# A change to a kernel

A Trainium2 kernel in raw Bass. Each change is traced through the code before it is run; then its result is given, and at the end why.

## The inputs

From the reference program:

~~~python
kernel_name = 'mk_gnn_preln_d4_gnn_r32_57c94d'
~~~

The reference program's inputs, by name, type and shape:

~~~text
x: float32 [3125, 64]
src: int32 [50000]
dst: int32 [50000]
edge_attr_16: float32 [50000, 16]
edge_attr_3: float32 [50000, 3]
edge_weight: float32 [50000]
L0_gnn_We: float32 [16, 64]
L0_gnn_be: float32 [64]
L0_gnn_W1: float32 [64, 64]
L0_gnn_b1: float32 [64]
L0_gnn_W2: float32 [64, 64]
L0_gnn_b2: float32 [64]
L2_gnn_W_node: float32 [3, 64, 64]
L2_gnn_W_e1: float32 [3, 3, 64]
L2_gnn_b_e1: float32 [3, 64]
L2_gnn_W_e2: float32 [3, 64, 64]
L2_gnn_b_e2: float32 [3, 64]
L2_gnn_Wa1: float32 [3, 131, 64]
L2_gnn_ba1: float32 [3, 64]
L2_gnn_Wa2: float32 [3, 64, 1]
L2_gnn_ba2: float32 [3, 1]
L2_gnn_bias: float32 [3, 64]
L2_gnn_ln_g: float32 [3, 64]
L2_gnn_ln_b: float32 [3, 64]
L3_gnn_W: float32 [64, 128]
L3_gnn_bn_gamma: float32 [64]
L3_gnn_bn_beta: float32 [64]
L3_gnn_bn_mean: float32 [64]
L3_gnn_bn_var: float32 [64]
~~~

## The kernel

This version passes the check below. Parts that the changes do not touch are left out, as marked.

~~~python
from contextlib import ExitStack
import concourse.bass as bass
from concourse import mybir
F32 = mybir.dt.float32
BF16 = mybir.dt.bfloat16
F16 = mybir.dt.float16
I16 = mybir.dt.int16
I32 = mybir.dt.int32
ALU = mybir.AluOpType
ACT = mybir.ActivationFunctionType
AX_X = mybir.AxisListType.X
N, E, D = 3125, 50000, 64
LO, HI = 125, 25
EP, EJ = 125, 400
DA, DB = 16, 3
T = 416
K = 4
U = 8
CH = 4
UC = U // CH
CT = K * UC
BODY = K * U
NB = T // BODY
assert NB * BODY == T and T >= E // 128 + HI
R = 4
STEPS, ALPHA = 10, 0.1
LAYERS = 3
LN_EPS = 1e-5
C = 24
C_ATT3, C_ONE, C_W, C_KEY, C_OTHER = DA, DA + DB, DA + DB + 1, DA + DB + 2, DA + DB + 3
C2, C2_KEY, C2_OTHER = 4, 0, 1
SG = 8
G2 = EJ // SG // 2
ROUND = 12582912.0
CB = 4
CG = -(-HI // CB)
CW = CB * LO
BINS = HI * CG
PER2 = 11
PER_U = (5, 6)
PER_BODY = PER2 * U // 2
STEPS_D = NB * PER_BODY
TABLE_W = 576
assert STEPS_D >= T - 1 + BINS - HI and STEPS_D <= TABLE_W and HI - (CG - 1) * CB == 1
EV = 2
EO = 4
DB0 = 6
NR = 8
GROUPS = (3, 3, 3, 3, 2, 3)
NG = len(GROUPS)
GROUP_AT = [NR + sum(GROUPS[:g]) for g in range(NG)]
assert NR + sum(GROUPS) == HI and GROUPS[-1] * CW <= HI * D
LATE_G = min(g for g in range(NG) if GROUP_AT[g] + GROUPS[g] > (CG - 2) * CB)
TURN_BANK = (6, 7, 5)
assert NR <= (CG - 2) * CB
GR, GC, GP = 4, EJ // 4, 32
CHUNKS = [4] + [8] * 12
CHUNK_AT = [sum(CHUNKS[:c]) for c in range(len(CHUNKS))]
NC_ = len(CHUNKS)
CR = max(CHUNKS)
assert sum(CHUNKS) == GC and GR * CHUNKS[0] == 2 * SG and CR * GR == 2 * 2 * SG
JR = 8
EP_L0, EP_L2, EP_L3 = 0, 1, 1 + LAYERS
AB, AP, MW = 7, 68, 96
assert (AB - 1) * AP + MW <= 512 and 4 * AB >= HI and AP > D
ACC_LAST = (HI - 1) // AB * 512 + (HI - 1) % AB * AP
PB = 5
NP = HI // PB
def gnn_kernel(nc, x, src, dst, edge_attr_16, edge_attr_3, edge_weight,
               We, be, W1, b1, W2, b2,
               W_node, W_e1, b_e1, W_e2, b_e2, Wa1, ba1, Wa2, ba2, bias2, ln_g, ln_b,
               W3, bn_gamma, bn_beta, bn_mean, bn_var, out):
    with ExitStack() as ctx:
        def sb(name, shape, dt=F32):
            return ctx.enter_context(nc.sbuf_tensor(name, shape, dt))
        def sem(name):
            return ctx.enter_context(nc.semaphore(name))
        rows_dst = nc.dram_tensor("rows_dst", [128 * T, C], F32).ap()
        rows_src = nc.dram_tensor("rows_src", [128 * T, C2], F32).ap()
        dense = nc.dram_tensor("dense", [CG, 128, HI, CW], F32).ap()
        table = nc.dram_tensor("table", [N, D], F32).ap()
        table2 = nc.dram_tensor("table2", [N, 2 * D], F32).ap()
        pair_rows = nc.dram_tensor("pair_rows", [GR, GC, EP], F16).ap()
        dst_rows = nc.dram_tensor("dst_rows", [GR, GC, EP], F16).ap()
        steps_of = nc.dram_tensor("steps_of", [3, BINS + 1], F32).ap()
        starts = nc.dram_tensor("starts", [2, HI], F32).ap()
        iota_row = sb("iota_row", [128, 128])
        iota_row_b = sb("iota_row_b", [128, 128], BF16)
        iota_col_h = sb("iota_col_h", [128, CW], F16)
        iota_p = sb("iota_p", [128, 1])
        ident = sb("ident", [128, 128])
        ident_b = sb("ident_b", [128, 128], BF16)
        p32 = sb("p32", [128, 1])
        g_of = sb("g_of", [128, 1])
        ones_b = sb("ones_b", [128, EJ], BF16)
        zeros = sb("zeros", [128, CW])
        zeros_b = sb("zeros_b", [128, 512], BF16)
        acc_at = sb("acc_at", [1, 2, T], I32)
        tab_at = sb("tab_at", [1, 2, T], I32)
        lo_src = sb("lo_src", [EP, EJ])
        dst_f = sb("dst_f", [EP, EJ])
        pos_src = sb("pos_src", [EP, EJ], I32)
        stage = sb("stage", [EP, 2, SG, C])
        stage_at = sb("stage_at", [EP, 2, SG], I32)
        xs = sb("xs", [LO, HI, D])
        nodes = sb("nodes", [128, 5, HI * D])
        hs, hs2, fs, t1, t2 = (nodes[0:LO, i, :].rearrange("p (h d) -> p h d", h=HI) for i in range(5))
        spare = nodes[:].rearrange("p i c -> p (i c)")
        src_one = spare[0:EP, 0:EJ * HI // 2].bitcast(BF16).rearrange("p (j s) -> p j s", j=EJ)
        spare_at = EJ * HI // 2
        prod = spare[0:EP, spare_at:spare_at + GR * CR * HI].rearrange("p (j s) -> p j s", s=HI)
        spare_at += GR * CR * HI
        junk = spare[0:EP, spare_at:spare_at + JR * 63].bitcast(F16).rearrange("p (k e) -> p k e", k=JR)[:, :, 0:EP]
        spare_at += JR * 63
        turned_keys = spare[0:GC, spare_at:spare_at + GR * EP].bitcast(F16).rearrange("p (s c) -> p s c", s=2)
        spare_at += GR * EP
        iota_d, iota_g, same_d, earlier_g = (spare[:, spare_at + 128 * i:spare_at + 128 * (i + 1)] for i in range(4))
        assert spare_at + 4 * 128 <= 5 * HI * D
        mean = sb("mean", [LO, HI])
        var = sb("var", [LO, HI])
        rstd = sb("rstd", [LO, HI])
# ... lines 122 to 150 left out
        WORDS = 35700
        arena = sb("arena", [128, WORDS])
        used = [0]
        def carve(shape, dt=F32):
            n = 1
            for d in shape[1:]:
                n *= d
            w = -(-n // 2) if dt in (BF16, F16) else n
            assert used[0] + w <= WORDS, (used[0], w)
            a = arena[0:shape[0], used[0]:used[0] + w]
            used[0] += w
            if dt != F32:
                a = a.bitcast(dt)[:, 0:n]
            if len(shape) > 2:
                names = "abcd"[:len(shape) - 1]
                a = a.rearrange(f"p ({' '.join(names)}) -> p {' '.join(names)}",
                                **{x: d for x, d in zip(names, shape[1:])})
            return a
        TABLES = 4 * TABLE_W + BINS + 1
        KEEP_FROM = WORDS - TABLES - HI * (CG * CB)
        used[0] = KEEP_FROM
        assert KEEP_FROM % 4 == 0 and TABLE_W % 4 == 0 and PER_BODY % 4 == 0
        bank_of = carve([1, TABLE_W], I32)
        need = carve([1, TABLE_W], I32)
        tile_of = carve([1, TABLE_W], I32)
        key_of = carve([1, TABLE_W], I32)
        bin_end = carve([1, BINS], I32)
        used[0] = WORDS - HI * (CG * CB)
        deg_parts = carve([128, HI, CG * CB])
        used[0] = 0
        key = carve([EP, 2, EJ])
        lo = carve([EP, 2, EJ])
        hi = carve([EP, 2, EJ])
        ta = carve([EP, 2, EJ])
        pair = carve([EP, EJ])
        hib = carve([EP, 2, EJ], BF16)
        in_tile = ta[:, 1, :]
        pos = hi[:, 0, :]
        pos_dst = carve([EP, EJ], I32)
        iota_t = carve([128, TABLE_W])
        bin_col = carve([128, 10])
        start_col = carve([128, 2])
        bin_end_f = carve([1, BINS])
        tables_from = used[0]
        begun = carve([128, 2, TABLE_W])
        bin_of = carve([1, TABLE_W])
        turn_of = carve([1, TABLE_W])
        used[0] = tables_from
        earlier = carve([128, HI, GC + 1])
        looked = carve([128, 2, HI, CR])
        dst_in = carve([128, 2, CR * EP], F16)
        tri = carve([EP, EP], F16)
        d_before = carve([HI, 128])
        all_d = carve([HI, 128])
        here = carve([128, HI])
        total = carve([128, HI])
        below = carve([128, HI])
# ... lines 208 to 215 left out
        d_start = carve([128, 1])
        base = carve([128, 2, HI])
        bin_from = carve([HI, CG])
        bin_to = carve([HI, CG])
# ... lines 220 to 223 left out
        zero = carve([1, 1])
        wgt = carve([EP, EJ])
        at3 = carve([EP, EJ, DB])
        key_i = carve([EP, 2, EJ], I32)
        pair_in = carve([EP, 2, GR, CR * EP], F16)
        dst_oneT = carve([128, 2, CR * EP])
        fill = carve([128, T // 8, C])
        fill2 = carve([128, T // 4, C2])
        at16 = carve([EP, EJ, DA])
        dst_one = carve([EP, 2, GC, GP], BF16)
        assert used[0] <= KEEP_FROM, (used[0], KEEP_FROM)
# ... lines 235 to 280 left out
        ps = ctx.enter_context(nc.psum_tensor("ps", [128, 8, 512], F32))
        flat = ps[:].rearrange("p b c -> p (b c)")
        TURN_AT = 6 * 512
        def projected(q, width):
            return flat[0:LO, q % 2 * 1536:q % 2 * 1536 + PB * 256].rearrange("p (k c) -> p k c", k=PB)[:, :, 0:width]
        def mlp_out(i):
            return ps[0:LO, 2 + i % 2 * 3, 0:PB * D].rearrange("p (k d) -> p k d", k=PB)
        FB = HI // AB
        acc_full = ps[0:LO, 0:FB, 0:AB * AP].rearrange("p g (b c) -> p g b c", b=AB)
        acc_rest = ps[0:LO, FB, 0:(HI - FB * AB) * AP].rearrange("p (b c) -> p b c", c=AP)
        def in_full(a):
            return a[:, 0:FB * AB].rearrange("p (g b) d -> p g b d", g=FB)
        def in_rest(a):
            return a[:, FB * AB:HI]
        def lin(u):
            return ps[:, 4 + u % 2, 0:K * D].rearrange("p (k d) -> p k d", k=K)
        LT = 3 * D
        local_ps = ps[:, 4:6, 0:2 * LT].rearrange("p q (k s d) -> p q k s d", k=2, s=3)
        edge_ps = ps[:, 4:6, 2 * LT:2 * LT + 2 * D].rearrange("p q (k d) -> p q k d", k=2)
        def payT0(v_):
            return ps[0:K * C, 4 + v_ % 2, K * D:K * D + 128]
        def payT_ps(bank):
            return ps[0:K * C, bank, 0:128]
# ... lines 304 to 383 left out
        staged = sem("staged")
        scattered = [sem("scattered0"), sem("scattered1")]
# ... lines 386 to 409 left out
        def layer_loads(l):
            a = [(wn[:], W_node[l]), (wa1[:, 0, :], Wa1[l, D:2 * D]), (wa1[:, 1, :], Wa1[l, 0:D]),
                 (we2[0:D, 0:D], W_e2[l]), (we2[D:2 * D, D:2 * D], W_e2[l]),
                 (wa2r[:], Wa2[l].rearrange("c o -> (c o)").partition_broadcast(128)),
                 (ba2c[:], ba2[l].partition_broadcast(128)),
                 (be2r[:], b_e2[l].partition_broadcast(LO))]
            for k in range(K):
                q, f = k // 2, (k % 2) * D
                r, o = C * k + C_ATT3, C * k + C_ONE
                a += [(wz[r:r + DB, k, :], Wa1[l, 2 * D:2 * D + DB]), (wz[o:o + 1, k, :], ba1[l].unsqueeze(0)),
                      (wt[r:r + DB, q, f:f + D], W_e1[l]), (wt[o:o + 1, q, f:f + D], b_e1[l].unsqueeze(0))]
            return a
        LW = 8 + 4 * K
        def norm_loads(l):
            return [(biasr[:], bias2[l].partition_broadcast(LO)), (lngr[:], ln_g[l].partition_broadcast(LO)),
                    (lnbr[:], ln_b[l].partition_broadcast(LO))]
        def hold(eng, semaphore, value):
            eng.wait_ge(semaphore, value)
            eng.sem_inc(held, 1)
        def load_values(eng, at_, lowest, highest):
            _, values = nc.values_load_multi_w_load_instructions(
                at_, engines=(eng.engine,), min_val=lowest, max_val=highest, skip_runtime_bounds_check_because=
                "the tables are worked out from counts of edges, and every entry is within its bounds by construction")
            return values
        def load_counts(eng, at_, lowest, highest):
            _, values = nc.values_load_multi_w_load_instructions(at_, engines=(eng.engine,), min_val=lowest, max_val=highest)
            return values
        def first_step(u):
            return u // 2 * PER2 + u % 2 * PER_U[0]
        def fours(eng, tables):
            held_values = {}
            def fetch(i, u):
                lo_, hi_ = first_step(u) // 4, (first_step(u) + PER_U[u % 2] - 1) // 4
                for q in range(lo_, hi_ + 1):
                    if u == 0 or q > (first_step(u) - 1) // 4:
                        for name, (table_, lowest, highest) in tables.items():
                            values = load_values(eng, table_[0:1, bass.ds(i * PER_BODY + 4 * q, 4)], lowest, highest)
                            for k in range(4):
                                held_values[name, 4 * q + k] = values[k]
            return held_values, fetch
        def over_units(ops, turn):
            for u in range(U):
                turn(0, u, min(u, 2), True)
            with ops.Fori(1, NB - 1) as i:
                for u in range(U):
                    turn(i, u, 2, True)
            for u in range(U):
                turn(NB - 1, u, 2, u + 1 < U)
        def of(array, v):
            return array[:, v % R]
        block = ctx.enter_context(nc.Block())
        @block.sync
        def _(sp):
            sp.dma_start(key_i[:, 1, :], dst.rearrange("(p j) -> p j", p=EP)).then_inc(loaded0, 16)
            sp.dma_start(key_i[:, 0, :], src.rearrange("(p j) -> p j", p=EP)).then_inc(loaded0, 16)
            for to, frm in loads:
                sp.dma_start(to, frm).then_inc(loaded, 16)
            sp.dma_start(wgt, edge_weight.rearrange("(p j) -> p j", p=EP)).then_inc(at_loaded, 16)
            sp.wait_ge(keys_copied, 2)
            for s, to in enumerate((pair_rows, dst_rows)):
# ... lines 470 to 472 left out
            def load_pairs(c):
                r0, n = CHUNK_AT[c], CHUNKS[c]
                sp.dma_start(pair_in[:, c % 2, :, 0:n * EP],
                             pair_rows[:, r0:r0 + n, :].rearrange("g r e -> g (r e)").partition_broadcast(EP)).then_inc(pair_loaded[c % 2], 16)
            def load_dsts(m):
                r0, n = CHUNK_AT[m % NC_], CHUNKS[m % NC_]
                for g in range(GR):
                    sp.dma_start(dst_in[GP * g:GP * (g + 1), m % 2, 0:n * EP],
                                 dst_rows[g, r0:r0 + n, :].rearrange("r e -> (r e)").partition_broadcast(GP)).then_inc(dst_loaded[m % 2], 16)
# ... lines 482 to 484 left out
            sp.wait_ge(consts, 2)
            by_part = rows_dst.rearrange("(p t) c -> p t c", p=128)
            for i in range(8):
                n = T // 8
                sp.dma_start(by_part[:, i * n:(i + 1) * n, :], fill).then_inc(filled, 16)
            sp.dma_start(at16, edge_attr_16.rearrange("(p j) c -> p j c", p=EP)).then_inc(at16_loaded, 16)
            sp.dma_start(at3, edge_attr_3.rearrange("(p j) c -> p j c", p=EP)).then_inc(at_loaded, 16)
            for c in range(2, NC_):
                sp.wait_ge(compared, GR * sum(CHUNKS[0:c - 1]))
# ... lines 494 to 519 left out
            def write_projected(to, frm, ph):
                for i in range(NP):
                    sp.wait_ge(proj_read, ph * NP + (i + 2))
                    bl = slice(i * PB, (i + 1) * PB)
                    for p in (slice(0, 112), slice(112, LO)):
                        sp.dma_start(to[p, bl], frm[p, bl]).then_inc(table_in, 16)
            def write_table(to, frm, n):
                sp.wait_ge(node_ready, n + 1)
                for p in (slice(0, 112), slice(112, LO)):
                    sp.dma_start(to[p], frm[p]).then_inc(table_in, 16)
            def stream(ep, frm, to):
                view = frm.rearrange("(p t) c -> p t c", p=128)
                with sp.Fori(0, NB) as i:
                    m = ep * NB + i
                    for c in range(CH):
                        sp.wait_ge(slots_free, m * U + (c + 1) * UC)
                        sp.dma_start(to[:, c, :, :], view[:, bass.ds(i * BODY + c * CT, CT), :]).then_inc(pay_in[c], 16)
            table_sb = table.rearrange("(p h) d -> p h d", p=LO)
            table2_sb = table2.rearrange("(p h) d -> p h d", p=LO)
            write_table(table_sb, hs[:], EP_L0)
            for h in range(2):
                sp.wait_ge(scattered[h], 16 * SG * G2)
            sp.wait_ge(blk_ready, 1)
            quarter = T // 4
            for i in range(4):
                ts = slice(i * quarter, (i + 1) * quarter)
                sp.dma_start(all_rows[:, ts, :], by_part[:, ts, :]).then_inc(all_in, 16)
            stream(EP_L0, rows_dst, pay)
            sp.wait_ge(acc_done, 1)
            for g in range(EO):
# ... lines 550 to 554 left out
            with sp.Fori(0, STEPS) as s:
                with sp.Fori(0, CG - 1) as c:
                    for g in range(NG):
                        sp.wait_ge(slot_used, (s * (CG - 1) + c) * NG + (g + 1))
                        if g == NG - 1:
                            sp.wait_ge(last_slot_free, 1)
                        sp.dma_start(slots[g], dense[bass.ds(c, 1), :, GROUP_AT[g]:GROUP_AT[g] + GROUPS[g], :].rearrange(
                            "o p b w -> (o p) b w")).then_inc(slot_in[g], 16)
            for l in range(LAYERS):
# ... lines 564 to 567 left out
                for to, frm in norm_loads(l):
                    sp.dma_start(to, frm).then_inc(norm_w, 16)
                write_projected(table2_sb, tab2, l + 1)
                stream(l + EP_L2, rows_dst, pay)
            write_projected(table_sb, t1[:], LAYERS + 1)
            for h in range(2):
                sp.wait_ge(scattered[h], 2 * 16 * SG * G2)
            stream(EP_L3, rows_src, pay2)
            sp.wait_ge(node_ready, EP_L3 + 2)
            sp.dma_start(out.rearrange("(p h) d -> p h d", p=LO), xs[:]).then_inc(out_done, 16)
            sp.wait_ge(out_done, 16)
        @block.gpsimd
        def _(pool):
            nc.gpsimd.iota(iota_row[:], [[1, 128]], base=0, channel_multiplier=0, allow_small_or_imprecise_dtypes=True)
            nc.gpsimd.iota(iota_p[:], [[0, 1]], base=0, channel_multiplier=1, allow_small_or_imprecise_dtypes=True)
            nc.gpsimd.iota(iota_t, [[1, TABLE_W]], base=0, channel_multiplier=0, allow_small_or_imprecise_dtypes=True)
            nc.gpsimd.iota(iota_d, [[0, GR], [1, GP]], base=0, channel_multiplier=0, allow_small_or_imprecise_dtypes=True)
            nc.gpsimd.iota(iota_g, [[1, GR], [0, GP]], base=0, channel_multiplier=0, allow_small_or_imprecise_dtypes=True)
            nc.gpsimd.memset(earlier[:, :, 0:1], 0.0)
            nc.gpsimd.memset(one_each[:], 1.0)
            nc.gpsimd.memset(all_d[:], 1.0)
            nc.gpsimd.memset(zero[:], 0.0)
            nc.gpsimd.memset(bin_col[:], 0.0)
            pool.drain()
            pool.sem_inc(consts, 1)
            nc.gpsimd.memset(stage[:, :, :, 0:C_ONE], 0.0)
            nc.gpsimd.memset(stage[:, :, :, C_ONE:C_ONE + 1], 1.0)
            nc.gpsimd.memset(stage[:, :, :, C_ONE + 1:C], 0.0)
            nc.gpsimd.memset(wl0[:], 0.0)
            nc.gpsimd.memset(wz[:], 0.0)
            nc.gpsimd.memset(wt[:], 0.0)
            nc.gpsimd.memset(we2[:], 0.0)
            nc.gpsimd.memset(floors[:, 0:LAYERS - 1], 0.0)
            nc.gpsimd.memset(floors[:, LAYERS - 1:LAYERS], -3.0e38)
            nc.gpsimd.memset(fill[:, :, 0:C_KEY], 0.0)
            nc.gpsimd.memset(fill[:, :, C_KEY:C_KEY + 1], -1.0)
            nc.gpsimd.memset(fill[:, :, C_KEY + 1:C], 0.0)
            nc.gpsimd.memset(fill2[:, :, C2_KEY:C2_KEY + 1], -1.0)
            nc.gpsimd.memset(fill2[:, :, C2_KEY + 1:C2], 0.0)
            pool.drain()
            pool.sem_inc(consts, 1)
            def scatter(n, to, copies, places, width, other=None):
                def prepare(i, h, wait):
                    js = bass.ds((i * 2 + h) * SG, SG)
                    if wait:
                        hold(pool, scattered[h], (i + n * G2) * (16 * SG))
                    for lo_c, hi_c, part in copies:
                        if hi_c is None and lo_c == other:
                            nc.gpsimd.tensor_copy(stage[:, h, :, lo_c].bitcast(I32), part[:, js])
                        elif hi_c is None:
                            nc.gpsimd.tensor_copy(stage[:, h, :, lo_c], part[:, js])
                        else:
                            nc.gpsimd.tensor_copy(stage[:, h, :, lo_c:hi_c], part[:, js, 0:hi_c - lo_c])
                    nc.gpsimd.tensor_copy(stage_at[:, h, :], places[:, js]).then_inc(staged, 1)
                def send(h, columns):
                    for j in columns:
                        nc.gpsimd.indirect_dma_start(
                            to, bass.IndirectOffsetOnAxis(ap=stage_at[:, h, j:j + 1], axis=0),
                            stage[:, h, j, 0:width], None).then_inc(scattered[h], 16)
                def two_groups(i, first, last):
                    for h in range(2):
                        hold(pool, staged, (i + n * G2) * 2 + (h + 1))
                        send(h, range(SG // 2))
                        if h == 0:
                            prepare(i, 1, not first)
                        elif not last:
                            prepare(i + 1, 0, True)
                        send(h, range(SG // 2, SG))
                prepare(0, 0, n > 0)
                two_groups(0, n == 0, False)
                with pool.Fori(1, G2 - 1) as i:
                    two_groups(i, False, False)
                two_groups(G2 - 1, False, True)
            def scatter_dst():
                for q in range(2 * G2):
                    h, j0 = q % 2, q * SG
                    pool.wait_ge(staged, q + 1)
                    pool.wait_ge(placed, next(c for c in range(NC_) if j0 + SG <= GR * (CHUNK_AT[c] + CHUNKS[c])) + 1)
                    for j in range(SG):
                        nc.gpsimd.indirect_dma_start(
                            rows_dst, bass.IndirectOffsetOnAxis(ap=pos_dst[:, j0 + j:j0 + j + 1], axis=0),
                            stage[:, h, j, :], None).then_inc(scattered[h], 16)
            def gather(ep, p, c_other, frm, width):
                hold(pool, table_in, 32 * (NP * ep + 1))
                with pool.Fori(0, NB) as i:
                    m = ep * NB + i
                    for c in range(CH):
                        pool.wait_ge(pay_in[c], 16 * (m + 1))
                        hold(pool, slots_free, m * U + (c + 1) * UC)
                        for u in range(c * U // CH, (c + 1) * U // CH):
                            for k in range(K):
                                j = (u * K + k) % CT
                                nc.gpsimd.indirect_dma_start(
                                    rows[:, u, k, 0:width], None, frm,
                                    bass.IndirectOffsetOnAxis(ap=p[:, c, j, c_other:c_other + 1].bitcast(I32), axis=0)).then_inc(gathered[u], 16)
            pool.wait_ge(filled, 16 * 8)
            scatter_dst()
            gather(EP_L0, pay, C_OTHER, table, D)
            pool.wait_ge(src_filled, 16 * 4)
            pool.wait_ge(made_rows, 1)
            pool.wait_ge(placed, 2 * NC_)
            scatter(1, rows_src, [(C2_KEY, None, lo_src[:]), (C2_OTHER, None, dst_f[:])], pos_src[:], C2, C2_OTHER)
            for l in range(LAYERS):
                gather(l + EP_L2, pay, C_OTHER, table2, 2 * D)
            gather(EP_L3, pay2, C2_OTHER, table, D)
        @block.vector
        def _(v):
            done = [0]
            def link(ins):
                done[0] += 1
                ins.then_inc(dve_step, 1)
                v.wait_ge(dve_step, done[0])
            def steps(loop, count, index):
                start, n = done[0], [0]
                def link_in(ins):
                    n[0] += 1
                    ins.then_inc(dve_step, 1)
                    v.wait_ge(dve_step, index * count + (start + n[0]))
                return link_in
            def over_d(a):
                return a.unsqueeze(2).to_broadcast([LO, HI, D])
            def over_hi(a):
                return a.unsqueeze(1).to_broadcast([LO, HI, D])
            sqrts = [0]
            def layer_norm(link, frm, to, tmp, n):
                link(nc.vector.tensor_reduce(mean[:], frm, AX_X, ALU.add))
                link(nc.vector.tensor_scalar(mean[:], mean[:], 1.0 / D, None, ALU.mult))
                link(nc.vector.tensor_tensor(to, frm, over_d(mean[:]), ALU.subtract))
                link(nc.vector.tensor_tensor(tmp, to, to, ALU.mult))
                link(nc.vector.tensor_reduce(var[:], tmp, AX_X, ALU.add))
                nc.vector.tensor_scalar(var[:], var[:], 1.0 / D, LN_EPS, ALU.mult, ALU.add).then_inc(sqrt_in, 1)
                v.wait_ge(sqrt_out, n + 1)
                link(nc.vector.reciprocal(rstd[:], rstd[:]))
                link(nc.vector.tensor_tensor(to, to, over_d(rstd[:]), ALU.mult))
            LN_LINKS = 7
# ... lines 703 to 715 left out
            v.wait_ge(loaded0, 16 * 2)
            link(nc.vector.tensor_copy(key, key_i))
            link(nc.vector.tensor_scalar(ta, key, 1.0 / HI, -0.48, ALU.mult, ALU.add))
            link(nc.vector.tensor_scalar(ta, ta, ROUND, None, ALU.add))
            link(nc.vector.tensor_scalar(lo, ta, -ROUND, None, ALU.add))
            link(nc.vector.scalar_tensor_tensor(hi, lo, -float(HI), key, ALU.mult, ALU.add))
            v.sem_inc(lo_ready, 1)
            nc.vector.tensor_copy(hib, hi)
            link(nc.vector.scalar_tensor_tensor(pair, hi[:, 1, :], float(HI), hi[:, 0, :], ALU.mult, ALU.add))
            v.sem_inc(keys_ready, 1)
            for q in range(4):
                js = slice(q * GC, (q + 1) * GC)
                if q >= 2:
                    v.wait_ge(counted, (GC * (q - 1) + 20 * GR - 1) // (20 * GR))
                nc.vector.tensor_tensor(dst_one[:, q % 2], hib[:, 1, js].unsqueeze(2).to_broadcast([EP, GC, GP]),
                                        iota_row_b[0:EP, 0:GP].unsqueeze(1).to_broadcast([EP, GC, GP]), ALU.is_equal)
                nc.vector.tensor_tensor(src_one[:, js, :], hib[:, 0, js].unsqueeze(2).to_broadcast([EP, GC, HI]),
                                        iota_row_b[0:EP, 0:HI].unsqueeze(1).to_broadcast([EP, GC, HI]),
                                        ALU.is_equal).then_inc(ones_made, 1)
# ... lines 735 to 742 left out
            def compare(upto):
                for j in range(done_tiles[0], upto):
                    r, g = divmod(j, GR)
                    c = next(x for x in range(NC_) if r < CHUNK_AT[x] + CHUNKS[x])
                    if r == CHUNK_AT[c] and g == 0:
                        v.wait_ge(pair_loaded[c % 2], 16 * (c // 2 + 1))
                    if j % (JR // 2) == 0 and j >= JR:
                        v.wait_ge(compared, j - JR // 2)
                    at = (r - CHUNK_AT[c]) * EP
                    nc.vector.scalar_tensor_tensor(junk[:, j % JR, :], pair_in[:, c % 2, g, at:at + EP], pair[:, j:j + 1], tri,
                                                   ALU.is_equal, ALU.mult, accum_out=in_tile[:, j:j + 1]).then_inc(compared, 1)
                done_tiles[0] = max(done_tiles[0], upto)
            def whole_tiles(to, count):
                link(nc.vector.tensor_scalar(to, count, 1.0 / 128, 0.5 - 1.0 / 256, ALU.mult, ALU.add))
                link(nc.vector.tensor_scalar(to, to, ROUND, None, ALU.add))
                link(nc.vector.tensor_scalar(to, to, -ROUND, 1.0, ALU.add, ALU.max))
# ... lines 759 to 772 left out
            link(nc.vector.tensor_tensor_scan(ends[:, 1, :], one_each, total, 0.0, ALU.mult, ALU.add))
            link(nc.vector.tensor_tensor(base[:, 0, :], ends[:, 1, :], total, ALU.subtract))
            compare(GR * CHUNKS[0] + 16)
            v.wait_ge(summed, 2)
            nc.vector.tensor_copy(col_sums, s7[:, 2 * HI:4 * HI].rearrange("p (x s) -> p x s", x=2))
            link(nc.vector.tensor_copy(d_start, s7[:, 4 * HI:4 * HI + 1]))
            link(nc.vector.tensor_scalar(row_end_128, d_start, 128.0, None, ALU.mult))
            link(nc.vector.tensor_copy(bin_from, base[0:HI, 0, 0::CB]))
            link(nc.vector.scalar_tensor_tensor(base[:, 0, :], base[:, 0, :], row_end_128[:, 0:1], below, ALU.add, ALU.add))
            def look_up(m):
                c = m % NC_
                r0, n = CHUNK_AT[c], CHUNKS[c]
                if m >= 2:
                    v.wait_ge(looked_up, m - 1)
                v.wait_ge(dst_loaded[m % 2], 16 * GR * (m // 2 + 1))
                nc.vector.tensor_scalar(dst_oneT[:, m % 2, 0:n * EP], dst_in[:, m % 2, 0:n * EP], p32[:, 0:1], None,
                                        ALU.is_equal).then_inc(oneT_ready, 1)
                nc.vector.tensor_tensor(looked[:, m % 2, :, 0:n], earlier[:, :, r0:r0 + n],
                                        base[:, m // NC_, :].unsqueeze(2).to_broadcast([128, HI, n]), ALU.add).then_inc(looked_ready, 1)
            def place(order, to):
                look_up(order * NC_)
                for c in range(NC_):
# ... lines 795 to 799 left out
                    if c + 1 < NC_:
                        look_up(m + 1)
                    js = slice(GR * r0, GR * (r0 + n))
                    v.wait_ge(looked_up, m + 1)
                    found = ps[0:EP, m % 2 * GR:(m % 2 + 1) * GR, 0:n * HI].rearrange("p g (r s) -> p g r s", r=n)
                    mine = src_one[:, js, :].rearrange("p (r g) s -> p g r s", g=GR)
                    kept_ = prod[:, 0:GR * n, :].rearrange("p (g r) s -> p g r s", g=GR)
                    pos_c, tq = pos[:, js], ta[:, 0, js]
                    for g in range(GR):
                        ins = nc.vector.tensor_tensor(kept_[:, g], found[:, g], mine[:, g], ALU.mult)
# ... lines 810 to 815 left out
                    link(nc.vector.scalar_tensor_tensor(pos_c, tq, -128.0, pos_c, ALU.mult, ALU.add))
                    nc.vector.scalar_tensor_tensor(to[:, js], pos_c, float(T), tq, ALU.mult, ALU.add).then_inc(placed, 1)
            place(0, pos_dst)
            whole_tiles(tiles, col_sums[:, 0, :])
# ... lines 820 to 841 left out
            def down(to, frm):
                link(nc.vector.tensor_scalar(to, frm, 1.0 / 128, -(0.5 - 1.0 / 256), ALU.mult, ALU.add))
                link(nc.vector.tensor_scalar(to, to, ROUND, None, ALU.add))
                link(nc.vector.tensor_scalar(to, to, -ROUND, None, ALU.add))
# ... lines 846 to 870 left out
            def step_sums(x):
                return ps[0:1, 2 * x:2 * x + 2, 0:TABLE_W // 2]
# ... lines 873 to 945 left out
            def by_two(a):
                return a.rearrange("p (q k) d -> p q k d", q=2)
            def add_local_rows(m, v_, n1, edge):
                v.wait_ge(lin_ready, m * U + (v_ + 1))
                v.wait_ge(gathered[v_ % U], 16 * K * (m + 1))
                to, at_ = (1, D) if edge else (0, 0)
                sums = by_two(of(s1, v_)[:, to])
                nc.vector.tensor_tensor(sums, local_ps[:, :, :, 0], by_two(rows[:, v_ % U, :, at_:at_ + D]), ALU.add).then_inc(add_a, 1)
                if edge:
                    nc.vector.tensor_tensor(by_two(of(s1, v_)[:, 0]), edge_ps, by_two(rows[:, v_ % U, :, 0:D]), ALU.add)
                v.wait_ge(add_a, n1 + 1)
                nc.vector.tensor_tensor(sums, sums, local_ps[:, :, :, 1], ALU.add).then_inc(add_b, 1)
                v.wait_ge(add_b, n1 + 1)
                nc.vector.tensor_tensor(sums, sums, local_ps[:, :, :, 2], ALU.add).then_inc(sum_ready, 1)
            v.wait_ge(pay_in[0], 16)
            link(nc.vector.memset(msg, 0.0))
            def turn_keys(i, v_):
                v.wait_ge(tr_ready, i * U + (v_ + 1))
                nc.vector.tensor_copy(of(payT, v_), payT0(v_)).then_inc(payT_ready, 1)
# ... lines 965 to 991 left out
            def take_turned(i):
                v.wait_ge(stT_done, i + 1)
                if i >= 2:
                    v.wait_ge(mlp_done, i - 1)
                tp = flat[0:D, TURN_AT:TURN_AT + PB * 128].rearrange("p (k c) -> p k c", k=PB)
                nc.vector.tensor_copy(hT[:, i % 2, :, 0:LO], tp[:, :, 0:LO]).then_inc(hT_ready, 1)
# ... lines 998 to 1024 left out
            def next_h(n, bank, first, count, h, h_next):
                bl = bass.ds(first, count)
                sums = ps[0:LO, bank, 0:count * 2 * D].rearrange("p (k c) -> p k c", k=count)
                v.wait_ge(turned, n + 3)
                nc.vector.tensor_tensor(t2[:, bl, :], h[:, bl, :], sums[:, :, 0:D], ALU.add).then_inc(dve_step, 1)
                v.wait_ge(dve_step, n * 2 + (start + 1))
                nc.vector.tensor_tensor(t2[:, bl, :], t2[:, bl, :], sums[:, :, D:2 * D], ALU.add).then_inc(turned_read, 1)
                v.wait_ge(turned_read, n + 2)
                nc.vector.tensor_tensor(kept_sums[:, 0:count, :], t2[:, bl, :], keep[:, bl].unsqueeze(2).to_broadcast([LO, count, D]),
                                        ALU.mult).then_inc(dve_step, 1)
                v.wait_ge(dve_step, n * 2 + (start + 2))
                nc.vector.tensor_tensor(h_next[:, bl, :], kept_sums[:, 0:count, :], fs[:, bl, :], ALU.add).then_inc(h_ready, 1)
# ... lines 1037 to 1049 left out
            COUNT = 9 + LN_LINKS
            for l in range(LAYERS):
                ln = [0]
                lstart = done[0]
                def lk(ins):
                    ln[0] += 1
                    ins.then_inc(dve_step, 1)
                    v.wait_ge(dve_step, l * COUNT + (lstart + ln[0]))
                v.wait_ge(layer_w, 16 * LW * (l + 1))
                lk(nc.vector.tensor_copy(floor[:], floors[:, bass.ds(l, 1)]))
                v.sem_inc(hs_ready, 1)
                hold(v, table_in, 32 * (NP * l + 1))
# ... lines 1062 to 1076 left out
                def message(m, v_, n1):
                    v.wait_ge(att_ready, n1 + 1)
                    nc.vector.tensor_tensor(of(msg, v_)[:, :, 0:D], of(s1, v_)[:, 0], of(att, v_).unsqueeze(2).to_broadcast([128, K, D]),
                                            ALU.mult).then_inc(msg_ready, 1)
                def turn2(i, u, before, more):
                    m = (l + EP_L2) * NB + i
                    n1 = (l * NB + i) * U + u
                    if before == 0:
                        one_hots(m, u, pay, C_KEY, False, True)
                    if more:
                        one_hots(m, u + 1, pay, C_KEY, False, True)
                    add_local_rows(m, u, n1, True)
                    v.wait_ge(sum_ready, m * U + (u + 1))
# ... lines 1090 to 1129 left out
            def turn3(i, u, before, more):
                m = i + EP_L3 * NB
                if before == 0:
                    one_hots(m, u, pay2, C2_KEY, False, True)
                if more:
                    one_hots(m, u + 1, pay2, C2_KEY, False, True)
                add_local_rows(m, u, (i + LAYERS * NB) * U + u, False)
# ... lines 1137 to 1141 left out
        def _(a):
            def root(to, frm, n):
                a.wait_ge(sqrt_in, n + 1)
                nc.scalar.activation(to, frm, ACT.Sqrt).then_inc(sqrt_out, 1)
            a.sem_inc(slot_used, NG)
            for g in range(EO):
                a.sem_inc(ev_out[g], 16)
            a.wait_ge(dve_consts, 1)
            for s in range(2):
                a.wait_ge(keys_turned, s + 1)
                nc.scalar.copy(turned_keys[:, s, :], ps[0:GC, 5 + s, 0:GR * EP]).then_inc(keys_copied, 1)
            for b in range(GC // 20):
                a.wait_ge(counted, b + 1)
                nc.scalar.copy(earlier[:, :, 1 + 20 * b:21 + 20 * b],
                               ps[:, b, 0:20 * HI].rearrange("p (r s) -> p s r", s=HI)).then_inc(counts_out, 1)
            a.wait_ge(lo_ready, 1)
            nc.scalar.copy(lo_src[:], lo[:, 0, :])
            nc.scalar.copy(dst_f[:], key[:, 1, :]).then_inc(made_rows, 1)
            def stage_rows(q):
                h, js = q % 2, slice(q * SG, (q + 1) * SG)
                if q >= 2:
                    a.wait_ge(scattered[h], q // 2 * (16 * SG))
                nc.scalar.copy(stage[:, h, :, 0:DA], at16[:, js, :])
                nc.scalar.copy(stage[:, h, :, C_ATT3:C_ATT3 + DB], at3[:, js, :])
                nc.scalar.copy(stage[:, h, :, C_W], wgt[:, js])
                nc.scalar.copy(stage[:, h, :, C_KEY], lo[:, 1, js])
                nc.scalar.copy(stage[:, h, :, C_OTHER].bitcast(I32), key_i[:, 0, js]).then_inc(staged, 1)
            a.wait_ge(at_loaded, 16 * 2)
            a.wait_ge(at16_loaded, 16)
            for q in range(G2):
                stage_rows(q)
            root(rstd[:], var[:], 0)
            a.wait_ge(bn_var_ready, 1)
            nc.scalar.activation(bnc[:, 1:2], bnc[:, 1:2], ACT.Sqrt)
            nc.scalar.activation(bnr[:, 3, :], bnr[:, 3, :], ACT.Sqrt).then_inc(bn_root_ready, 1)
            for q in range(G2, 2 * G2):
                stage_rows(q)
            a.wait_ge(blk_ready, 1)
            def evict(d, c, at_col, q, g, end):
                blocks = CB if g < CG - 1 else 1
                slot, bank = q % EO, DB0 + q % EV
                b = d * CG + g
                a.wait_ge(ev_out[slot], c * (16 * CB * CG // EO) + 16 * (q // EO + 1))
                hold(a, built, end)
                for r in range(blocks):
                    ins = nc.scalar.activation(ev[:, slot, r * LO:(r + 1) * LO], ps[:, bank, r * LO:(r + 1) * LO], ACT.Copy,
                                               accum_out=deg_parts[:, bass.ds(d, 1), g * CB + r])
                ins.then_inc(ev_ready, 1)
                a.wait_ge(ev_ready, b + 1)
                nc.scalar.copy(ps[:, bank, 0:blocks * LO], zeros[:, 0:blocks * LO]).then_inc(bank_free, 1)
                to = dense[bass.ds(c, 1), :, g * CB:g * CB + blocks, at_col:at_col + LO].rearrange("o p b w -> (o p) b w")
                a.dma_start(to, ev[:, slot, 0:blocks * LO].rearrange("p (b w) -> p b w", b=blocks)).then_inc(ev_out[slot], 16)
            def ends_of(d):
                return load_counts(a, bin_end[0:1, bass.ds(d * CG, CG)], PER2 + 1, PER2 + STEPS_D)
            with a.Fori(0, CG - 1) as c:
                for dd in range(CB):
# ... lines 1198 to 1204 left out
            def payload(m, v_, bank):
                a.wait_ge(slots_free, m * U + (v_ + U - R + 1))
                a.wait_ge(tr_ready, m * U + (v_ + 1))
                nc.scalar.copy(of(payT, v_), payT_ps(bank)).then_inc(payT_ready, 1)
            def take_turned(ph):
                for i in range(NP):
                    q = ph * NP + i
                    a.wait_ge(stT_done, q + 1)
                    a.wait_ge(proj_done, q)
                    tp = flat[0:D, TURN_AT:TURN_AT + PB * 128].rearrange("p (k c) -> p k c", k=PB)
                    nc.scalar.copy(hT[:, i % 2, :, 0:LO], tp[:, :, 0:LO]).then_inc(hT_ready, 1)
            for i in range(NP):
                a.wait_ge(mlp_done, i + 1)
# ... lines 1218 to 1224 left out
            def take(n, to, frm):
                a.wait_ge(turned, n + 1)
                nc.scalar.copy(to, frm).then_inc(oT_ready, 1)
            with a.Fori(0, STEPS) as s:
                with a.Fori(0, (CG - 1) // 2) as i:
# ... lines 1230 to 1235 left out
            for l in range(LAYERS):
                a.wait_ge(w_mm, 2 * l + 1)
                nc.scalar.copy(wnT[:], ps[0:D, 7, 0:D]).then_inc(w_prep, 1)
                a.wait_ge(w_mm, 2 * l + 2)
                nc.scalar.copy(wcat[:, 0:D], wn[:])
                nc.scalar.copy(wcat[:, D:3 * D], ps[0:D, 7, 128:128 + 2 * D]).then_inc(w_prep, 1)
                a.wait_ge(hs_ready, l + 2)
                take_turned(l + 1)
                def turn2(i, u, before, more):
                    m = (l + EP_L2) * NB + i
                    def prepare(v_):
                        payload(m, v_, 6)
                        n1 = (l * NB + i) * U + v_
                        a.wait_ge(hid_done, n1 + 1)
                        nc.scalar.activation(of(hid, v_), hid_ps, ACT.Relu).then_inc(hid_ready, 1)
                        a.wait_ge(ohT_done, n1 + 1)
                        nc.scalar.copy(of(ohT, v_), ohT_ps).then_inc(ohT_ready, 1)
                    if before == 0:
                        prepare(u)
# ... lines 1255 to 1264 left out
            def turn3(i, u, before, more):
                m = i + EP_L3 * NB
                def prepare(v_):
                    a.wait_ge(slots_free, m * U + (v_ + U - R + 1))
                    a.wait_ge(ohT_done, (i + LAYERS * NB) * U + (v_ + 1))
                    nc.scalar.copy(of(ohT, v_), ohT_ps).then_inc(ohT_ready, 1)
                if before == 0:
                    prepare(u)
                if more:
                    prepare(u + 1)
                a.wait_ge(sum_ready, m * U + (u + 1))
                nc.scalar.activation(of(msg, u)[:, :, 0:D], of(s1, u)[:, 0], ACT.Silu).then_inc(msg_ready, 1)
            over_units(a, turn3)
        @block.tensor
        def _(pe):
            def mm(to, lhsT, rhs, start=True, stop=True):
                return nc.tensor.matmul(to, lhsT, rhs, start=start, stop=stop, skip_group_check=True)
# ... lines 1282 to 1285 left out
            for x, keys in enumerate((pair, hi[:, 1, :])):
# ... lines 1287 to 1289 left out
                ins.then_inc(keys_turned, 1)
            for j in range(EJ):
                r, g = divmod(j, GR)
                if j % GC == 0:
# ... lines 1294 to 1335 left out
            def load4(at_, lowest, highest):
                return load_values(pe, at_, lowest, highest)
# ... lines 1338 to 1353 left out
            def clear(ep):
                if not (isinstance(ep, int) and ep == 0):
                    pe.wait_ge(acc_read, ep)
                for b in range(FB + 1):
                    ins = mm(ps[:, b, :], zeros_b[:, 0:128], zeros_b[:], stop=False)
                return ins
            def finish_pass():
                mm(ps[:, FB, :], zeros_b[:, 0:128], zeros_b[:], start=False).then_inc(acc_done, 1)
            def load_unit(table_, side, i, v_, highest):
                return load4(table_[0:1, side, bass.ds(i * BODY + v_ * K, K)], 0, highest)
            def turn_payload(m, v_, to):
                c = v_ % U // UC
                if v_ % UC == 0:
                    pe.wait_ge(pay_in[c], 16 * (m + (v_ // U + 1)))
                j = v_ * K % CT
                nc.tensor.transpose(to, pay[:, c, j:j + K, :].rearrange("p k c -> p (k c)"), ident[:]).then_inc(tr_ready, 1)
            def sum_up(i, m, v_, side):
                offs = load_unit(acc_at, side, i, v_, ACC_LAST)
                pe.wait_ge(oh_ready, m * U + (v_ + 1))
                pe.wait_ge(msg_ready, m * U + (v_ + 1))
                for k in range(K):
                    ins = mm(flat[:, bass.ds(offs[k], MW)], of(oh, v_)[:, k, :], of(msg, v_)[:, k, :], start=False, stop=False)
                ins.then_inc(slots_free, 1)
# ... lines 1377 to 1396 left out
            def turn_next(i):
                for k in range(PB):
                    ins = nc.tensor.transpose(flat[0:D, TURN_AT + k * 128:TURN_AT + k * 128 + LO], hs[:, i * PB + k, :],
                                              ident[0:LO, 0:LO])
                ins.then_inc(stT_done, 1)
            def second_product(i):
                pe.wait_ge(uT_ready, i + 1)
                if i >= 2:
                    pe.wait_ge(proj_read, i)
                for k in range(PB):
                    ins = mm(mlp_out(i)[:, k, :], uT[:, i % 2, k, 0:LO], w2s[:])
                ins.then_inc(proj_done, 1)
# ... lines 1409 to 1420 left out
            pe.wait_ge(kept_in, 16 * CG)
            def times(bank, h, b, bin_, width, half, first, last):
                return mm(ps[half * D:(half + 1) * D, bank, 0:width], h[:, b, :], bin_, start=first, stop=last)
            def turn(n, bank, frm, count):
                pe.wait_ge(oT_ready, n + 1)
                pe.wait_ge(turned_read, n)
                for k in range(count):
                    ins = nc.tensor.transpose(ps[0:LO, bank, k * 128:(k + 1) * 128], frm[:, k * LO:(k + 1) * LO], ident[:])
                ins.then_inc(turned, 1)
# ... lines 1430 to 1455 left out
            pe.wait_ge(turned_read, CG * STEPS + 1)
            def project(ph, w, width):
                turn_next(0)
                for i in range(NP):
                    q = ph * NP + i
                    hold(pe, hT_ready, q + 1)
                    if i + 1 < NP:
                        turn_next(i + 1)
                    hold(pe, proj_read, q)
                    for k in range(PB):
                        ins = mm(projected(i, width)[:, k, :], hT[:, i % 2, k, 0:LO], w[:, 0:width])
                    ins.then_inc(proj_done, 1)
            def turn_one_hots(m, v_):
                pe.wait_ge(oh_ready, m * U + (v_ + 1))
                for k in range(K):
                    ins = nc.tensor.transpose(ohT_ps[:, k, :], of(ohb, v_)[:, k, :], ident_b[:])
                ins.then_inc(ohT_done, 1)
            def add_local(v_, offs):
                table_rows = local_b.rearrange("p h s d -> p (h s d)")
                for k in range(K):
                    ins = mm(ps[:, 4 + k // 2, k % 2 * LT:(k % 2 + 1) * LT], ohT[0:LO, v_ % R, k, :],
                             table_rows[:, bass.ds(offs[k], LT)], start=k % 2 == 0)
                return ins
# ... lines 1479 to 1492 left out
                    def hidden(v_):
                        pe.wait_ge(payT_ready, m * U + (v_ + 1))
                        for q in range(K // 2):
                            ins = mm(hid_ps[:, q, :], wt[:, q, :], of(payT, v_))
                        ins.then_inc(hid_done, 1)
                        turn_one_hots(m, v_)
# ... lines 1499 to 1525 left out
            def turn3(i, u, before, more):
                m = i + EP_L3 * NB
                offs = load_unit(tab_at, 0, i, u, (HI - 1) * LT)
                if before == 0:
                    turn_one_hots(m, u)
                pe.wait_ge(ohT_ready, (i + LAYERS * NB) * U + (u + 1))
                pe.wait_ge(sum_ready, m * U + u)
                add_local(u, offs).then_inc(lin_ready, 1)
                if more:
                    turn_one_hots(m, u + 1)
                if before == 2:
                    sum_up(i, m, u - 2, 0)
# ... lines 1538 to 1541 left out
_INS = ['x', 'src', 'dst', 'edge_attr_16', 'edge_attr_3', 'edge_weight',
# ... lines 1543 to 1546 left out
_OUTS = [((N, D), 'float32')]
def kernel(**inputs):
# ... lines 1549 to 1554 left out
    for name in _INS:
        a = _np.ascontiguousarray(inputs[name])
        arrays[f"in_{name}_dram"] = a
        args.append(nc.dram_tensor(f"in_{name}_dram", a.shape, _mybir.dt.from_np(a.dtype), kind="ExternalInput").ap())
    for i, (shape, dtype) in enumerate(_OUTS):
        dt = _mybir.dt.from_np(_np.dtype(dtype))
        args.append(nc.dram_tensor(f"out_{i}_dram", shape, dt, kind="ExternalOutput").ap())
# ... lines 1562 to 1566 left out
~~~

## The check

Each version is built for the chip and then run in the instruction-level simulator with its race detector on. The run must end, and the outputs must be finite and agree with the reference within bounds. A version can fail by a data race, a semaphore race, a deadlock, NaN or inf, wrong values, a read of memory that it has not written, or a refusal by the build. The simulator fills memory that was never written with NaN and refuses most reads of bytes that still belong to an earlier tile. The race detector takes semaphore waits and drains, with what follows from them, as order. Queue order serves between TensorE's matmuls and transposes, except in the row-tile case below; on another engine it does not order a compute instruction's write after an earlier compute instruction's read, whatever the distance. It also counts as data races, when nothing orders them, two engines on one PSUM bank and 32-partition quadrant, reads included; two matmuls from different row tiles of one tiling mode into one bank and quadrant; and two Pool instructions in which different Q7 cores both read or both write the same 16 partitions, the cores being counted from each operand's start partition. A wait on an engine's compute instruction covers its earlier compute instructions. Most reads of SBUF or PSUM bytes last written under another tensor's name are refused, padding included.

## Change 1, to the kernel above

~~~diff
--- before.py
+++ after.py
@@ -75,7 +75,8 @@
             return ctx.enter_context(nc.sbuf_tensor(name, shape, dt))
         def sem(name):
             return ctx.enter_context(nc.semaphore(name))
-        rows_dst = nc.dram_tensor("rows_dst", [128 * T, C], F32).ap()
+        rows_all = nc.dram_tensor("rows_dst", [128 * T + (128 - EP) * EJ, C], F32).ap()
+        rows_dst = rows_all[0:128 * T]
         rows_src = nc.dram_tensor("rows_src", [128 * T, C2], F32).ap()
         dense = nc.dram_tensor("dense", [CG, 128, HI, CW], F32).ap()
         table = nc.dram_tensor("table", [N, D], F32).ap()
@@ -100,7 +101,7 @@
         lo_src = sb("lo_src", [EP, EJ])
         dst_f = sb("dst_f", [EP, EJ])
         pos_src = sb("pos_src", [EP, EJ], I32)
-        stage = sb("stage", [EP, 2, SG, C])
+        stage = sb("stage", [128, 2, SG, C])
         stage_at = sb("stage_at", [EP, 2, SG], I32)
         xs = sb("xs", [LO, HI, D])
         nodes = sb("nodes", [128, 5, HI * D])
@@ -186,7 +187,8 @@
         hib = carve([EP, 2, EJ], BF16)
         in_tile = ta[:, 1, :]
         pos = hi[:, 0, :]
-        pos_dst = carve([EP, EJ], I32)
+        pos_all = carve([128, EJ], I32)
+        pos_dst = pos_all[0:EP]
         iota_t = carve([128, TABLE_W])
         bin_col = carve([128, 10])
         start_col = carve([128, 2])
@@ -583,6 +585,7 @@
             nc.gpsimd.iota(iota_t, [[1, TABLE_W]], base=0, channel_multiplier=0, allow_small_or_imprecise_dtypes=True)
             nc.gpsimd.iota(iota_d, [[0, GR], [1, GP]], base=0, channel_multiplier=0, allow_small_or_imprecise_dtypes=True)
             nc.gpsimd.iota(iota_g, [[1, GR], [0, GP]], base=0, channel_multiplier=0, allow_small_or_imprecise_dtypes=True)
+            nc.gpsimd.iota(pos_all, [[1, EJ]], base=128 * T - EP * EJ, channel_multiplier=EJ)
             nc.gpsimd.memset(earlier[:, :, 0:1], 0.0)
             nc.gpsimd.memset(one_each[:], 1.0)
             nc.gpsimd.memset(all_d[:], 1.0)
@@ -613,17 +616,17 @@
                         hold(pool, scattered[h], (i + n * G2) * (16 * SG))
                     for lo_c, hi_c, part in copies:
                         if hi_c is None and lo_c == other:
-                            nc.gpsimd.tensor_copy(stage[:, h, :, lo_c].bitcast(I32), part[:, js])
+                            nc.gpsimd.tensor_copy(stage[0:EP, h, :, lo_c].bitcast(I32), part[:, js])
                         elif hi_c is None:
-                            nc.gpsimd.tensor_copy(stage[:, h, :, lo_c], part[:, js])
+                            nc.gpsimd.tensor_copy(stage[0:EP, h, :, lo_c], part[:, js])
                         else:
-                            nc.gpsimd.tensor_copy(stage[:, h, :, lo_c:hi_c], part[:, js, 0:hi_c - lo_c])
+                            nc.gpsimd.tensor_copy(stage[0:EP, h, :, lo_c:hi_c], part[:, js, 0:hi_c - lo_c])
                     nc.gpsimd.tensor_copy(stage_at[:, h, :], places[:, js]).then_inc(staged, 1)
                 def send(h, columns):
                     for j in columns:
                         nc.gpsimd.indirect_dma_start(
                             to, bass.IndirectOffsetOnAxis(ap=stage_at[:, h, j:j + 1], axis=0),
-                            stage[:, h, j, 0:width], None).then_inc(scattered[h], 16)
+                            stage[0:EP, h, j, 0:width], None).then_inc(scattered[h], 16)
                 def two_groups(i, first, last):
                     for h in range(2):
                         hold(pool, staged, (i + n * G2) * 2 + (h + 1))
@@ -645,7 +648,7 @@
                     pool.wait_ge(placed, next(c for c in range(NC_) if j0 + SG <= GR * (CHUNK_AT[c] + CHUNKS[c])) + 1)
                     for j in range(SG):
                         nc.gpsimd.indirect_dma_start(
-                            rows_dst, bass.IndirectOffsetOnAxis(ap=pos_dst[:, j0 + j:j0 + j + 1], axis=0),
+                            rows_all, bass.IndirectOffsetOnAxis(ap=pos_all[:, j0 + j:j0 + j + 1], axis=0),
                             stage[:, h, j, :], None).then_inc(scattered[h], 16)
             def gather(ep, p, c_other, frm, width):
                 hold(pool, table_in, 32 * (NP * ep + 1))
@@ -1161,11 +1164,11 @@
                 h, js = q % 2, slice(q * SG, (q + 1) * SG)
                 if q >= 2:
                     a.wait_ge(scattered[h], q // 2 * (16 * SG))
-                nc.scalar.copy(stage[:, h, :, 0:DA], at16[:, js, :])
-                nc.scalar.copy(stage[:, h, :, C_ATT3:C_ATT3 + DB], at3[:, js, :])
-                nc.scalar.copy(stage[:, h, :, C_W], wgt[:, js])
-                nc.scalar.copy(stage[:, h, :, C_KEY], lo[:, 1, js])
-                nc.scalar.copy(stage[:, h, :, C_OTHER].bitcast(I32), key_i[:, 0, js]).then_inc(staged, 1)
+                nc.scalar.copy(stage[0:EP, h, :, 0:DA], at16[:, js, :])
+                nc.scalar.copy(stage[0:EP, h, :, C_ATT3:C_ATT3 + DB], at3[:, js, :])
+                nc.scalar.copy(stage[0:EP, h, :, C_W], wgt[:, js])
+                nc.scalar.copy(stage[0:EP, h, :, C_KEY], lo[:, 1, js])
+                nc.scalar.copy(stage[0:EP, h, :, C_OTHER].bitcast(I32), key_i[:, 0, js]).then_inc(staged, 1)
             a.wait_ge(at_loaded, 16 * 2)
             a.wait_ge(at16_loaded, 16)
             for q in range(G2):
~~~

### Trace

1. Hunks in order.
- DRAM: `rows_all` takes the name "rows_dst" with `128 * T + (128 - EP) * EJ` rows; `rows_dst` becomes its slice `[0:128*T]`.
- `stage` grows from 125 to 128 partitions.
- Arena: `pos_all = carve([128, EJ], I32)`, with `pos_dst = pos_all[0:EP]`.
- Pool: a new iota into `pos_all`, before the first drain.
- `scatter`: `stage[:, ...]` becomes `stage[0:EP, ...]` in three copies and in the DMA source.
- `scatter_dst`: destination `rows_all`, indices `pos_all[:, j0+j]`, source `stage[:, h, j, :]`, now on 128 partitions.
- ScalarE `stage_rows`: five copies narrowed to `stage[0:EP, ...]`.

2. Index range. 128*T = 128*416 = 53248; the added rows are 3*400 = 1200, so `rows_all` has 54448 rows. The iota base is 53248 - 125*400 = 3248. Partition 125 column 0 gives 3248 + 50000 = 53248, the first added row. Partition 127 column 399 gives 3248 + 127*400 + 399 = 54447, the last row. Is any index outside? No, 54447 < 54448. Partitions 125 to 127 over 400 columns give 1200 distinct rows, so no two padding writes meet and none falls on a real row.

3. Partitions 0 to 124 also receive iota values, 3248 to 53247, which would be wrong positions if used. `place(0, pos_dst)` overwrites `to[:, js]` chunk by chunk and increments `placed`. `scatter_dst` waits on `placed` for the first chunk whose end covers `j0 + SG`. For q = 0 the need is 8 columns; chunk 0 covers 4*4 = 16, so it waits for 1. For q = 2 the need is 24; chunk 1 covers 48, so it waits for 2. For q = 49 the need is 400; chunk 12 is required, so it waits for 13. Every index column read has therefore been replaced on partitions 0 to 124, while partitions 125 to 127 keep the iota.

4. Could the iota on Pool land after, or race with, VectorE's write of `pos_dst`? The iota stands before `nc.gpsimd.memset(earlier[:, :, 0:1], 0.0)`, `pool.drain()` and `pool.sem_inc(consts, 1)`. VectorE's `look_up(0)` reads `earlier[:, :, r0:r0 + n]` with r0 = 0, which is the column that memset writes. The only signal Pool sends out after that memset and before scattering is through `consts`, behind a drain that also covers the iota. The VectorE wait itself is in left-out lines; the unchanged reading of `earlier` column 0 needs that very ordering. `place` writes `to` only after `look_up`, so the write follows the iota.

5. Is the iota's result visible to the descriptor generation on Pool, including cores other than the writers? The Trainium skill's GPSIMD page says consecutive Pool instructions are not a barrier between Q7 cores. Here two `pool.drain()` calls and the waits on `filled`, `staged` and `placed` stand between the iota and the first indirect DMA, so the drain closes it.

6. Iota operand: int32 tile in SBUF, start partition 0, pattern `[[1, 400]]`, multiplier 400. Largest value 54447, far below 2^24. The float iotas carry `allow_small_or_imprecise_dtypes`; this one has an int32 output and values that fit. The carve returns `arena[0:128, ...].bitcast(I32)`, 400 words per partition as before.

7. Arena. Word offset: key, lo, hi and ta take 800 each, pair 400, hib 400 (800 halves), so `pos_all` occupies words 4000 to 4400 before and after. Only partitions 125 to 127 are new. Could another buffer overwrite those three partitions while the scatter still reads them? The next carve begins at 4400 and `tables_from` lies beyond. A second-phase buffer over these words that spans 128 partitions would also overwrite `pos_dst`. `all_rows` loads follow `sp.wait_ge(scattered[h], 16 * SG * G2)`. Later carve lines are left out; no printed line writes only the last three partitions.

8. Who writes `stage` on partitions 125 to 127? Pool memsets `0:C_ONE` (0 to 19), `C_ONE` (19) and `C_ONE + 1:C` (20 to 23) over `stage[:, :, :, ...]`, now 128 partitions: all 24 columns of both halves. ScalarE never touches those partitions. The scattered padding rows are zeros with a one: written and finite. These memsets are drained before the DMAs.

9. ScalarE copies against the memsets: `a.wait_ge(at16_loaded, 16)` follows a load SP issues after `sp.wait_ge(consts, 2)`, so the memsets are finished. Sources `at16`, `at3`, `wgt`, `lo`, `key_i` have 125 partitions, matching `stage[0:EP]`. The left out `.bitcast(I32)` concern: `stage[0:EP, h, :, C_OTHER]` is 4-byte to 4-byte, so the step does not change.

10. Reuse of `stage`: is a DMA with 128 partitions counted differently? The skill's DMA page says SWDGE posts all 16 increments whatever the shape. Group q issues 8 DMAs, adding 128 to `scattered[q%2]`. ScalarE at q = 2 waits for 128, at q = 3 for 128, at q = 49 for 24*128 = 3072. G2 = 400//8//2 = 25, total 3200, which equals `16 * SG * G2`. The counts stand.

11. Second scatter: `to` is `rows_src`, `stage_at` has 125 partitions, source `stage[0:EP, h, j, 0:width]`. Shapes agree, and `rows_src` needs no added rows. Each Pool copy still starts at partition 0 on both sides, so the core mapping is not shifted.

12. Readers of the enlarged DRAM tensor. `by_part` rearranges `rows_dst`, 53248 rows at offset 0, as 128 x 416; `stream` views the same. The eight fills write exactly those rows, and `pool.wait_ge(filled, 16 * 8)` precedes the scatter. The added 1200 rows are never filled and never read. Reads of real rows still wait for both `scattered` totals.

13. SBUF growth: `stage` keeps 2*8*24 words per partition, so no space changes.

14. Weighing: no fault was found in bounds, counts, shapes or order. The riskiest new access is the iota over partitions that VectorE later fills, closed by `pool.drain()` with `pool.sem_inc(consts, 1)` and by the `placed` waits; the padding indices close at 54447 against 54448 rows. The remaining doubt lies in the left-out arena lines. The forecast is a pass.

Verdict before the run: it passes the check (chance of passing: 90 in 100).

### Result

The version passed the check. It also gave the right result on a Trainium2 chip.

## Why change 1 passed

A near version failed with a data race:

~~~text
RaceCondition: Serialization hazard (Pool instruction with Q7 core 6 writing SBUF partitions 96-111 then Pool instruction with Q7 core 0 writing SBUF partitions 96-111): the earlier instruction is Pool instruction #10 and engine Pool is only synchronized with Pool instructions through #4 when the current instruction issues; two Q7 cores both reading, or both writing, the same 16 SBUF partitions at the same time can corrupt data and hang the Pool engine (seen on trn2 hardware). Make the Pool engine wait for the earlier instruction's completion before it issues the current one.
Earlier instruction:
[cut]
~~~

From that version to this one:

~~~diff
--- before.py
+++ after.py
@@ -586,5 +586,5 @@
             nc.gpsimd.iota(iota_d, [[0, GR], [1, GP]], base=0, channel_multiplier=0, allow_small_or_imprecise_dtypes=True)
             nc.gpsimd.iota(iota_g, [[1, GR], [0, GP]], base=0, channel_multiplier=0, allow_small_or_imprecise_dtypes=True)
-            nc.gpsimd.iota(pos_all[96:128], [[1, EJ]], base=128 * T - (EP - 96) * EJ, channel_multiplier=EJ)
+            nc.gpsimd.iota(pos_all, [[1, EJ]], base=128 * T - EP * EJ, channel_multiplier=EJ)
             nc.gpsimd.memset(earlier[:, :, 0:1], 0.0)
             nc.gpsimd.memset(one_each[:], 1.0)
~~~

The easiest place to break is the new Pool instruction, `nc.gpsimd.iota(pos_all, [[1, EJ]], base=128 * T - EP * EJ, channel_multiplier=EJ)`. It stands among undrained iotas and memsets; the first printed `pool.drain()` comes after them. The rule, from the message and the check, is that two Pool instructions must not have different Q7 cores writing the same 16 partitions without a wait or an explicit drain between them, the cores being counted from each operand's start partition.

Here `pos_all` starts at partition 0, as does every printed operand beside it. Core 6 writes partitions 96-111 in each full-height one, so core k meets only itself and no wait is needed.

The near version wrote `pos_all[96:128]`. Counted from 96, its core 0 owns 96-111, which core 6 owns in an instruction starting at 0. The message names exactly that pair of cores, with Pool synchronized only through #4 while the earlier instruction is #10; #10 is likely one of the full-height iotas just before. The bytes need not overlap.

Both bases give partition 125, column 0 the value 53248, so the full-height form keeps the padding rows. The extra values on partitions 0 to 124 are harmless: `place(0, pos_dst)` overwrites them before the `placed` waits let the scatter read them. This version passed on the chip too.

The trace in hindsight. The forecast was right. No step that the verdict rests on proved false; in step 8 the columns of `0:C_ONE` are 0 to 18, not 0 to 19, and the three memsets still cover all 24. The deciding fact is in step 6, "start partition 0", but the trace did not apply it to the cores. Step 5 tested only whether the scatter sees the iota, and step 11 only the second scatter's copies, so the overlap between the new iota and its undrained neighbours was never tested. Step 3 rightly closed the overwritten values.

Step 4's VectorE wait and step 7's later carves rested on left-out lines; the simulator and chip passes settle both for this version, as they do the bounds of step 2 and the counts of step 10.

To carry over. When a change adds a Pool compute instruction among others with no drain or wait between, compare the start partitions: a start of 96 beside a full-height operand that starts at 0 puts two Q7 cores on the same 16 partitions even when the tiles are different.
